# A change to a kernel

A Trainium2 kernel in raw Bass. Each change is traced through the code before it is run; then its result is given, and at the end why.

## The inputs

From the reference program:

~~~python
kernel_name = 'mk_recurrent_d2_jaxref_r8_9d55b3'
~~~

The reference program's inputs, by name, type and shape:

~~~text
L0_attn_x: float32 [1, 2048, 128]
L0_attn_W: float32 [256, 128]
L0_ffn_conv_w: float32 [128, 128, 3]
L0_ffn_conv_b: float32 [128]
L0_ffn_wqkv: float32 [384, 128]
L0_ffn_bqkv: float32 [384]
L0_ffn_wo: float32 [128, 128]
L0_ffn_bo: float32 [128]
L0_ffn_ln1_g: float32 [128]
L0_ffn_ln1_b: float32 [128]
L0_ffn_gate_w: float32 [128, 8]
L0_ffn_gate_b: float32 [8]
L0_ffn_w1: float32 [8, 128, 512]
L0_ffn_b1: float32 [8, 512]
L0_ffn_w2: float32 [8, 512, 128]
L0_ffn_b2: float32 [8, 128]
L0_ffn_ln2_g: float32 [128]
L0_ffn_ln2_b: float32 [128]
L1_attn_w_norm: float32 [128]
L1_attn_W_in: float32 [512, 128]
L1_attn_W_dt: float32 [256, 256]
L1_attn_b_dt: float32 [256]
L1_attn_W_out: float32 [128, 256]
L1_ffn_Wr: float32 [128, 16]
L1_ffn_br: float32 [16]
L1_ffn_W1: float32 [16, 128, 512]
L1_ffn_W3: float32 [16, 128, 512]
L1_ffn_W2: float32 [16, 512, 128]
L1_ffn_gamma: float32 [16, 128]
L1_ffn_beta: float32 [16, 128]
~~~

## The kernel

This version passes the check below. Parts that the changes do not touch are left out, as marked.

~~~python
from contextlib import ExitStack
import concourse.bass as bass
from concourse import mybir
ALU = mybir.AluOpType
ACT = mybir.ActivationFunctionType
AX = mybir.AxisListType
F32 = mybir.dt.float32
BF16 = mybir.dt.bfloat16
U32 = mybir.dt.uint32
P = 128
N = 2048
T = N // P
CH = 512
C = N // CH
TC = CH // P
EPS = 1e-5
H = 16
DH = P // H
PARTS = 3
# ... lines 20 to 22 left out
RING = 4
VW = 32
E0, F0 = 8, 512
E1, F1 = 16, 512
# ... lines 27 to 32 stand in the diff
for _name, _w in (("ident", P), ("conv", 3 * P), ("qkv", 3 * P), ("gru", 2 * P),
                  ("wo", P), ("gate", E0), ("wr", E1), ("win", 2 * INNER), ("wdt", 2 * INNER),
                  ("wout", 2 * P)):
    MATS[_name] = (_at, _at + _w)
    _at += _w
MATS_W = _at
MATS_1 = MATS["gru"][1]
# ... lines 40 to 46 stand in the diff
ROWS = {}
_at = 0
for _name, _w in (("bv", P), ("bo", P), ("ln2_g", P), ("ln2_b", P),
                  ("gate_b", E0), ("br", E1), ("iota", NT)):
# ... lines 51 to 54 left out
PICK = 32
class Chain:
    def __init__(self, eng, sem):
        self.eng, self.sem, self.base, self.n = eng, sem, 0, 0
    def did(self, ins):
        ins.then_inc(self.sem, 1)
        self.n += 1
    def settle(self):
        self.eng.wait_ge(self.sem, self.base + self.n)
    def step(self, ins):
        self.did(ins)
        self.settle()
# ... lines 67 to 72 left out
        self.banks, self.before, at = steps, {}, 0
# ... lines 74 to 77 left out
    def n(self, step, c=None):
        return self.before[step] + (self.banks[step] if c is None else c + 1)
def bank_of(n):
    return (n - 1) % 8
def build(nc, x, mats, cols, rows, b2, gains, pick, tri, w1, w2, w_all, out):
    with ExitStack() as ctx:
        def sb(name, shape, dt=F32):
            return ctx.enter_context(nc.sbuf_tensor(name, shape, dt))
# ... lines 86 to 92 stand in the diff
        big = sb("big", [P, E1 * W_ALL])
        qf = big[:, 0:N]
        kf = big[:, N:2 * N]
        qparts = big[:, 2 * N:4 * N - N // 2].bitcast(BF16).rearrange("p (a n) -> p a n", a=PARTS)
        kparts = big[:, 4 * N - N // 2:5 * N].bitcast(BF16).rearrange("p (a n) -> p a n", a=PARTS)
        q_ring = big[:, 5 * N:7 * N].bitcast(BF16)
        k_ring = big[:, 7 * N:9 * N].bitcast(BF16)
        probs_f = big[:, 9 * N:11 * N]
        probs = probs_f.rearrange("p (s q) -> p s q", s=8)
        V = big[:, 11 * N:12 * N].rearrange("p (t d) -> p t d", t=T)
        Vo = sb("Vo", [P, T * VW + CH])
# ... lines 104 to 106 left out
        ctx_sb = sb("ctx_sb", [P, T, P])
        mat_sb = sb("mat_sb", [P, MATS_W])
        col_sb = sb("col_sb", [P, COLS_W])
# ... lines 110 to 113 left out
        w1_buf = sb("w1_buf", [P, 2, F0])
# ... lines 115 to 128 left out
        x1 = xn
# ... lines 130 to 133 left out
        gate_parts = sb("gate_parts", [P, T, PARTS * PICK], BF16)
# ... lines 135 to 138 left out
        xn2 = xn
        xn2T = tmpT
        hN = ctx_sb
# ... lines 142 to 146 left out
        y1 = xcT[:, :].rearrange("p (t d) -> p t d", t=T)
        y2 = tmpT[:, :].rearrange("p (t d) -> p t d", t=T)
# ... lines 149 to 155 left out
        top_i = sb("top_i", [P, T, 8], U32)
        top_f = sb("top_f", [P, 2, T])
        wgt = sb("wgt", [P, 2, T])
        hot = w2_buf[:, 0, :].rearrange("p (k t e) -> p k t e", k=2, t=T)
        hot_w = sb("hot_w", [P, T, 2 * E1])
        hot_wT = ctx_sb[0:2 * E1, :, :].rearrange("p t d -> p (t d)")
        mask = sb("mask", [P, T, E1], BF16)
        reset = sb("reset", [P, E1, T])
        n_tiles = sb("n_tiles", [P, E1])
        end = sb("end", [P, E1])
# ... lines 166 to 175 stand in the diff
        y_ring = xnT[:, 0:LOOP * P].rearrange("p (s d) -> p s d", s=LOOP)
# ... lines 177 to 184 stand in the diff
            return mat_sb[:, MATS[name][0]:MATS[name][1]]
        def col(name, i=0):
            return col_sb[:, COLS[name][0] + i:COLS[name][0] + i + 1]
        def row(name):
            return row_sb[:, ROWS[name][0]:ROWS[name][1]]
        ident = mat("ident")
# ... lines 191 to 195 left out
        cols_in = sem("cols_in")
# ... lines 197 to 200 left out
        pool_chain = sem("pool_chain")
# ... lines 202 to 246 left out
        zero_out = sem("zero_out")
# ... lines 248 to 255 left out
        te_set = sem("te_set")
        scattered = sem("scattered")
# ... lines 258 to 262 left out
        s_gated = sem("s_gated")
        xt_in = [sem(f"xt_in{i}") for i in range(4)]
        xt_mm = sem("xt_mm")
# ... lines 266 to 269 left out
        gt_mm = sem("gt_mm")
        gt_act = sem("gt_act")
        yt_mm = sem("yt_mm")
        yt_dve = sem("yt_dve")
# ... lines 274 to 279 stand in the diff
        hot_act = sem("hot_act")
        gain_mm = sem("gain_mm")
        mixed = sem("mixed")
        silu1 = sem("silu1")
        done = sem("done")
        e_mm = sem("e_mm")
        e_act = sem("e_act")
# ... lines 287 to 296 left out
        C_MM = Steps(U=C, O=C, Y=C, G=1, p=C, s=2)
# ... lines 298 to 300 left out
        E_MM = Steps(R=C, S=C)
        D_MM = Steps(A=C, L=1, B=C, U=2 * C, K=1, M=2 * C, Z=2 * C, Y=C)
        D_ACT = Steps(A=C, B=C, U=2 * C, M=2 * C, Z=2 * C)
        D_DVE = Steps(L=1, K=1, Y=C)
        H1B, H3B, GB, XB, YB = 0, 2, 4, 5, 6
# ... lines 306 to 310 left out
        def d_free(eng):
            eng.wait_ge(z_used, 2 * C)
        @block.sync
        def _(sp):
# ... lines 315 to 323 left out
            for par in range(2):
                sp.dma_start(w1_buf[:, par, :], w1[par]).then_inc(w1_in[par], 16)
# ... lines 326 to 332 left out
            def load_head(h, landed):
                at = bass.ds((h % RING) * N, N)
                for a in range(PARTS):
# ... lines 336 to 339 left out
                    sp.dma_start(k_ring[rows_a, at],
                                 parts_dram[1, :, bass.ds(h * DH, DH), :]).then_inc(landed, 16)
            def place_maxima(m):
                sp.wait_ge(mt_copied, m + 1)
                at = (m // C % RING) * N + (m % C) * CH
                sp.dma_start(q_ring[MROW:KS, bass.ds(at, CH)], mT[:, :]).then_inc(m_rows, 16)
# ... lines 346 to 364 left out
            sp.wait_ge(o_used, H)
            sp.wait_ge(c_mm, 1)
            for k in range(4):
                w = E1 * W_ALL // 4
                sp.dma_start(big[:, k * w:(k + 1) * w], w_all[:, k * w:(k + 1) * w]).then_inc(wall_in, 16)
            for e in range(2, E0, 2):
                for par in range(2):
                    sp.wait_ge(h_mm, C * FT * (e + par - 1))
                    sp.dma_start(w1_buf[:, par, :], w1[e + par]).then_inc(w1_in[par], 16)
                    sp.wait_ge(y_mm, C * FT * (e + par - 1))
                    sp.dma_start(w2_buf[:, par, :], w2[e + par]).then_inc(w2_in[par], 16)
# ... lines 376 to 400 stand in the diff
                sp.dma_start(xo[:, c * TC:(c + 1) * TC, :], x_sb[:, c * TC:(c + 1) * TC, :]).then_inc(out_done, 16)
            sp.wait_ge(out_done, 16 * C)
        @block.gpsimd
        def _(pool):
            ch = Chain(pool, pool_chain)
            nc.gpsimd.memset(xnT[:, 0:1], 0.0).then_inc(edges_set, 1)
            pool.wait_ge(edges_set, 1)
            nc.gpsimd.memset(xnT[:, N + 1:N + 2], 0.0).then_inc(edges_set, 1)
# ... lines 409 to 414 left out
            ch.step(nc.gpsimd.memset(Vh[:, :, :], 0.0))
            ch.step(nc.gpsimd.memset(Vh[:, :, DH:DH + 1], 1.0))
            nc.gpsimd.memset(gate_parts[:, :, :], 0.0).then_inc(consts_set, 1)
# ... lines 418 to 427 stand in the diff
            def split_maxima(m):
                pool.wait_ge(mx_chunk, m + 1)
                ch.step(nc.gpsimd.tensor_tensor(m_parts[:, 0, :], neg_m[:, :], zeros[:, :], ALU.add))
                ch.step(nc.gpsimd.tensor_tensor(m_rest[:, :], neg_m[:, :], m_parts[:, 0, :], ALU.subtract))
                ch.step(nc.gpsimd.tensor_tensor(m_parts[:, 1, :], m_rest[:, :], zeros[:, :], ALU.add))
                ch.step(nc.gpsimd.tensor_tensor(m_rest[:, :], m_rest[:, :], m_parts[:, 1, :], ALU.subtract))
                nc.gpsimd.tensor_tensor(m_parts[:, 2, :], m_rest[:, :], zeros[:, :], ALU.add).then_inc(mp_ready, 1)
# ... lines 435 to 438 left out
            with pool.Fori(1, C) as m:
# ... lines 440 to 442 left out
            with pool.Fori(0, H - 1) as h:
                with pool.Fori(0, C) as c:
                    m = C * (h + 1) + c
                    ch.at(start + 4 * m)
                    pool.wait_ge(mt_ready, m)
# ... lines 448 to 467 stand in the diff
            act.dma_start(mat_sb[:, P:MATS_1], mats[:, P:MATS_1]).then_inc(mats_in, 16)
            act.dma_start(col_sb[:, :], cols[:, :]).then_inc(cols_in, 16)
            act.dma_start(row_sb[:, :], rows.partition_broadcast(P)).then_inc(rows_in, 16)
# ... lines 471 to 475 left out
            nc.scalar.copy(ident_bf[:, :], ident).then_inc(identb_set, 1)
            for c in range(C):
                n = PA_MM.n("T", c)
                act.wait_ge(pa_mm, n)
                nc.scalar.copy(xnT[:, 1 + c * CH:1 + (c + 1) * CH], PS[:, bank_of(n), :]).then_inc(pa_act, 1)
            act.wait_ge(cols_in, 16)
            for c in range(C):
                n = PA_MM.n("X", c)
                act.wait_ge(pa_mm, n)
                nc.scalar.activation(xcT[:, c * CH:(c + 1) * CH], PS[:, bank_of(n), :], ACT.Identity,
                                     bias=col("conv_b")).then_inc(pa_act, 1)
# ... lines 487 to 495 left out
            for c in range(C):
# ... lines 497 to 499 left out
                nc.scalar.activation(sT[:, at], PS[:, bank_of(n), :], ACT.Relu).then_inc(gru_sig, 1)
                nc.scalar.activation(sig_h[:, at], PS[:, bank_of(n), :], ACT.Sigmoid).then_inc(pa_act, 1)
                n = PA_MM.n("GD", 2 * c + 1)
                act.wait_ge(pa_mm, n)
                nc.scalar.activation(gate_z[:, at], PS[:, bank_of(n), :], ACT.Sigmoid).then_inc(gru_sig, 1)
                nc.scalar.activation(gate_c[:, at], PS[:, bank_of(n), :], ACT.Sigmoid, scale=-1.0).then_inc(pa_act, 1)
            def copy_maxima(m):
# ... lines 507 to 509 left out
                nc.scalar.copy(mT[:, :], PS[0:PARTS * TC, MISC, 0:P // 2].bitcast(BF16)).then_inc(mt_copied, 1)
# ... lines 511 to 517 left out
            def copy_output(h):
# ... lines 519 to 521 left out
                nc.scalar.copy(o_sum[:, :], PS[:, PVB, :]).then_inc(o_copied, 1)
# ... lines 523 to 536 left out
            for c in range(C):
                act.wait_ge(c_mm, C_MM.n("U", c))
                nc.scalar.copy(ctxT[:, c * CH:(c + 1) * CH], PS[:, bank_of(C_MM.n("U", c)), :]).then_inc(c_act, 1)
# ... lines 540 to 543 left out
            for c in range(C):
                act.wait_ge(c_mm, C_MM.n("Y", c))
                nc.scalar.activation(x1T[:, c * CH:(c + 1) * CH], PS[:, bank_of(C_MM.n("Y", c)), :], ACT.Identity,
                                     bias=col("ln1_b"), scale=col("ln1_g")).then_inc(c_act, 1)
            act.wait_ge(probs_exp, 1)
            nc.scalar.activation(gate_p[:, :, :], gate_p[:, :, :], ACT.Exp).then_inc(probs_exp, 1)
            for c in range(C):
                act.wait_ge(c_mm, C_MM.n("p", c))
                nc.scalar.copy(pT[:, c * CH:(c + 1) * CH], PS[0:E0, bank_of(C_MM.n("p", c)), :]).then_inc(c_act, 1)
            for c in range(2):
                act.wait_ge(c_mm, C_MM.n("s", c))
                nc.scalar.copy(p_stack[:, c * 2 * CH:(c + 1) * 2 * CH],
                               PS[0:PARTS * PICK, bank_of(C_MM.n("s", c)), :].bitcast(BF16)).then_inc(c_act, 1)
            def rectify(e, c, f):
# ... lines 558 to 561 left out
                act.nop().then_inc(bias_seen, 1)
                nc.scalar.activation(h_relu[:, f % 2, :], PS[:, HB + f % 2, :], ACT.Relu,
                                     bias=col_sb[:, bass.ds(COLS["b1"][0] + e * FT + f, 1)]).then_inc(h_act, 1)
# ... lines 565 to 567 left out
            with act.Fori(1, E0) as e:
                for c in range(C):
                    for f in range(FT):
                        rectify(e, c, f)
# ... lines 572 to 579 stand in the diff
                    .then_inc(ln_std, 1)
            for c in range(C):
                act.wait_ge(norm2, c + 1)
                nc.scalar.activation(x1[:, c * TC:(c + 1) * TC, :], x1[:, c * TC:(c + 1) * TC, :], ACT.Silu)\
# ... lines 584 to 590 left out
            for c in range(C):
                act.wait_ge(d_mm, D_MM.n("A", c))
                nc.scalar.copy(xn2T[:, c * CH:(c + 1) * CH], PS[:, bank_of(D_MM.n("A", c)), :]).then_inc(d_act, 1)
            act.wait_ge(rms_inv, 1)
            act.wait_ge(norm3, T)
            for t in range(T):
                nc.scalar.activation(hN[:, t, :], xn2[:, t, :], ACT.Copy, scale=rms[:, t:t + 1]).then_inc(h_norm, 1)
            act.wait_ge(route_exp, 1)
            nc.scalar.activation(rp[:, :, :], rp[:, :, :], ACT.Exp).then_inc(route_exp, 1)
            for c in range(C):
                act.wait_ge(d_mm, D_MM.n("B", c))
                nc.scalar.activation(hT[:, c * CH:(c + 1) * CH], PS[:, bank_of(D_MM.n("B", c)), :], ACT.Copy,
                                     scale=col("w_norm")).then_inc(d_act, 1)
# ... lines 604 to 609 left out
            for j in range(2):
                for c in range(C):
                    n = D_MM.n("M", j * C + c)
                    act.wait_ge(d_mm, n)
                    if j:
                        act.wait_ge(te_set, 1)
                    nc.scalar.activation(lam[j][:, c * CH:(c + 1) * CH], PS[:, bank_of(n), :], ACT.Sigmoid,
                                         bias=col("b_dt", j)).then_inc(d_act, 1)
            act.wait_ge(pos_set, 1)
            for j in range(2):
                for c in range(C):
# ... lines 621 to 624 left out
                    nc.scalar.activation(z_tmp[c], PS[:, bank_of(n), :], ACT.Silu).then_inc(d_act, 1)
            def copy_slots(n, k):
                act.wait_ge(xt_mm, n + 1)
                if not (isinstance(n, int) and n < 4):
                    act.wait_ge(g_mm, n - 3)
                nc.scalar.copy(xtT[:, k % 4, :], PS[:, XB, 0:P]).then_inc(xt_act, 1)
# ... lines 631 to 635 left out
            def copy_hidden(n, k):
# ... lines 637 to 639 left out
                nc.scalar.copy(hidT[:, k % 2, :], PS[:, GB, :]).then_inc(gt_act, 1)
            def roots(b, half):
                act.wait_ge(y_var, b + 1)
                at = slice(4 * half, 4 * half + 4)
                nc.scalar.activation(y_rstd[:, at], y_rstd[:, at], ACT.Sqrt).then_inc(y_std, 1)
# ... lines 645 to 666 left out
            for c in range(C):
                act.wait_ge(hot_mm, c + 1)
                nc.scalar.copy(hot_wT[:, c * CH:(c + 1) * CH], PS[0:2 * E1, c, :]).then_inc(hot_act, 1)
# ... lines 670 to 674 left out
        def _(dve):
            ch = Chain(dve, dve_chain)
            v = nc.vector
            def norm_stats(buf, c):
# ... lines 679 to 684 left out
                v.tensor_scalar(rstd[:, c * TC:(c + 1) * TC], moments[:, c * TC:(c + 1) * TC, 1], EPS, None,
                                ALU.add).then_inc(ln_var, 1)
            def norm_apply(out_buf, buf, c, calls, tile_done):
                dve.wait_ge(ln_std, C * calls + c + 1)
                ch.step(v.reciprocal(rstd[:, c * TC:(c + 1) * TC], rstd[:, c * TC:(c + 1) * TC]))
                for t in range(c * TC, (c + 1) * TC):
                    v.tensor_scalar(out_buf[:, t, :], buf[:, t, :], moments[:, t, 0:1], rstd[:, t:t + 1],
                                    ALU.subtract, ALU.mult).then_inc(tile_done, 1)
# ... lines 693 to 709 left out
            for c in range(C):
                n = PA_MM.n("V", c)
                dve.wait_ge(pa_mm, n)
                v.tensor_tensor(V[:, c * TC:(c + 1) * TC, :],
                                PS[:, bank_of(n), :].rearrange("p (t d) -> p t d", t=TC),
                                row("bv").unsqueeze(1).broadcast_to([P, TC, P]), ALU.add).then_inc(pa_dve, 1)
# ... lines 716 to 723 left out
            def maxima(m, c, upto=TC, since=0):
                for j in range(since, upto):
                    if j == 0 and not (isinstance(m, int) and m < 2):
                        dve.wait_ge(mx_chunk, m - 1)
                    for half in range(2):
                        dve.wait_ge(mx_ready, 8 * m + 2 * j + half + 1)
# ... lines 730 to 738 left out
            def normalise(h):
                dve.wait_ge(ot_ready, h + 1)
                o = PS[:, MISC, :].rearrange("p (i c w) -> p i c w", i=TC, c=C)
                inv = o_inv[:, :].rearrange("p (i c) -> p i c", i=TC)
                ch.step(v.reciprocal(inv, o[:, :, :, DH]))
                v.tensor_tensor(ctx_sb[:, :, bass.ds(h * DH, DH)].rearrange("p (c i) d -> p i c d", c=C),
                                o[:, :, :, 0:DH], inv.unsqueeze(3).broadcast_to([P, TC, C, DH]),
# ... lines 746 to 752 stand in the diff
            with dve.Fori(1, H - 2) as h:
                ch.at(start + h)
                m = C * h + C + 1
                maxima(m, 1)
# ... lines 757 to 761 left out
            ch.at(start + H - 2)
            m = C * (H - 1) + 1
# ... lines 764 to 774 left out
            for c in range(C + 1):
                if c < C:
                    n = C_MM.n("O", c)
                    dve.wait_ge(c_mm, n)
                    v.tensor_tensor(chunk(x1, c), PS[:, bank_of(n), :].rearrange("p (t d) -> p t d", t=TC),
                                    bc("bo"), ALU.add).then_inc(c_dve, 1)
# ... lines 781 to 785 left out
            v.tensor_tensor(gate_p[:, :, :], PS[:, bank_of(C_MM.n("G")), 0:T * E0].rearrange("p (t e) -> p t e", e=E0),
                            row("gate_b").unsqueeze(1).broadcast_to([P, T, E0]), ALU.add).then_inc(c_dve, 1)
# ... lines 788 to 794 left out
            v.tensor_tensor(gate_p[:, :, :], gate_p[:, :, :], gate_s[:, :].unsqueeze(2).broadcast_to([P, T, E0]),
                            ALU.mult).then_inc(pp_ready, 1)
# ... lines 797 to 804 left out
            dve.nop().then_inc(pp_ready, 1)
# ... lines 806 to 825 left out
            for c in range(C + 1):
                if c < C:
                    dve.wait_ge(e_act, c + 1)
                    norm_stats(x1, c)
                if c > 0:
# ... lines 831 to 833 left out
                    v.tensor_tensor(chunk(x1, c - 1), chunk(x1, c - 1), bc("ln2_b"), ALU.add).then_inc(norm2, 1)
            for c in range(C):
# ... lines 836 to 838 left out
                v.tensor_tensor(chunk(x1, c), chunk(x1, c),
                                PS[:, bank_of(n + C), :].rearrange("p (t d) -> p t d", t=TC),
                                ALU.mult).then_inc(e_dve, 1)
                dve.wait_ge(e_dve, c + 1)
                v.tensor_tensor(chunk(x_sb, c), chunk(x_sb, c), chunk(x1, c), ALU.add).then_inc(x_ready, 1)
# ... lines 844 to 850 left out
            v.tensor_scalar(rms[:, :], rms[:, :], EPS, None, ALU.add).then_inc(rms_sum, 1)
            dve.wait_ge(rms_root, 1)
            v.reciprocal(rms[:, :], rms[:, :]).then_inc(rms_inv, 1)
# ... lines 854 to 856 left out
            v.tensor_tensor(rp[:, :, :], PS[:, bank_of(D_MM.n("L")), 0:T * E1].rearrange("p (t e) -> p t e", e=E1),
                            row("br").unsqueeze(1).broadcast_to([P, T, E1]), ALU.add).then_inc(d_dve, 1)
# ... lines 859 to 877 left out
                ch.did(v.tensor_tensor(hot[:, k, :, :], row("iota")[:, 0:E1].unsqueeze(1).broadcast_to([P, T, E1]),
                                       over_e(top_f[:, k, :]), ALU.is_equal))
            ch.settle()
            v.tensor_tensor(mask[:, :, :], hot[:, 0, :, :], hot[:, 1, :, :], ALU.add).then_inc(mask_set, 1)
# ... lines 882 to 888 left out
            ch.step(v.tensor_scalar(te_thr[:, :], row("iota")[:, 0:T], float(P), None, ALU.mult))
# ... lines 890 to 893 left out
            ch.step(v.tensor_tensor_scan(end[:, :], reset[:, 0, 1:2].broadcast_to([P, E1]), n_tiles[:, :], 0.0,
                                         ALU.mult, ALU.add))
            ch.step(v.tensor_tensor(upto[:, :, :], upto[:, :, :], tot[:, :, :], ALU.subtract))
            ch.step(v.tensor_tensor(n_tiles[:, :], end[:, :], n_tiles[:, :], ALU.subtract))
            ch.step(v.scalar_tensor_tensor(upto[:, :, :], n_tiles[:, :].unsqueeze(2).broadcast_to([P, E1, T]), float(P),
                                           upto[:, :, :], ALU.mult, ALU.add))
            v.tensor_tensor(place[:, :, :], upto[:, :, :].rearrange("p e t -> p t e"), kb[:, 0, :, :],
                            ALU.add).then_inc(d_dve, 1)
            dve.wait_ge(d_dve, D_DVE.n("K"))
            for k in range(2):
                ch.did(v.tensor_tensor(hot_w[:, :, k * E1:(k + 1) * E1], hot[:, k, :, :], over_e(wgt[:, k, :]), ALU.mult))
            ch.settle()
# ... lines 906 to 918 stand in the diff
                ch.step(v.tensor_tensor_scan(lam[j][:, :], lam[j][:, :], u[j][:, :], 0.0, ALU.mult, ALU.subtract))
            for j in range(2):
                for c in range(C):
                    dve.wait_ge(d_act, D_ACT.n("Z", j * C + c))
                    v.tensor_tensor(lam[j][:, c * CH:(c + 1) * CH], lam[j][:, c * CH:(c + 1) * CH], z_tmp[c],
                                    ALU.mult).then_inc(z_used, 1)
            for c in range(C):
                n = D_MM.n("Y", c)
                dve.wait_ge(d_mm, n)
                v.tensor_tensor(chunk(s1, c), PS[:, bank_of(n), :].rearrange("p (t d) -> p t d", t=TC),
                                chunk(xn2, c), ALU.add).then_inc(d_dve, 1)
            dve.wait_ge(d_dve, D_DVE.n("Y"))
            dve.nop().then_inc(s_gated, C)
# ... lines 932 to 941 stand in the diff
                ch.did(dve.nop())
                ch.step(v.bn_aggr(y_mom[:, k, :], y_st[:, k, :]))
# ... lines 944 to 952 stand in the diff
                ch.settle()
                dve.nop().then_inc(y_norm, 1)
            def experts_dve(b, first, last):
                for k in range(LOOP):
                    n = LOOP * b + k
                    if not (last and k == LOOP - 1):
# ... lines 959 to 972 stand in the diff
                experts_dve(b, False, False)
                assert ch.n == per, ch.n
            ch.at(start + (NT // LOOP - 2) * per)
            experts_dve(NT // LOOP - 1, False, True)
# ... lines 977 to 983 stand in the diff
                ch.did(v.tensor_tensor(chunk(y2, c), chunk(y2, c), g2, ALU.mult))
                ch.settle()
                ch.step(v.tensor_tensor(chunk(y1, c), chunk(y1, c), chunk(y2, c), ALU.add))
                v.tensor_tensor(chunk(y1, c), chunk(y1, c), shift, ALU.add).then_inc(mixed, 1)
            for c in range(C):
                dve.wait_ge(silu1, c + 1)
                ch.step(v.tensor_tensor(chunk(y1, c), chunk(y1, c), chunk(s1, c), ALU.mult))
                v.tensor_tensor(chunk(x_sb, c), chunk(x_sb, c), chunk(y1, c), ALU.add).then_inc(done, 1)
        @block.tensor
        def _(pe):
            pe.wait_ge(ident_in, 16)
            def transposes(c):
                def mms(bank):
                    for i in range(TC):
                        pe.wait_ge(xn_ready, c * TC + i + 1)
                        last = pe.transpose(bank[:, i * P:(i + 1) * P], xn[:, c * TC + i, :], ident)
                    return last
                return mms
            def conv(c):
                def mms(bank):
                    pe.wait_ge(pa_act, min(c + 2, C))
                    for k in range(3):
                        last = pe.matmul(bank, mat("conv")[:, k * P:(k + 1) * P], xnT[:, c * CH + k:c * CH + k + CH],
# ... lines 1007 to 1012 left out
            def values(c):
                def mms(bank):
                    for i in range(TC):
                        t = c * TC + i
                        last = pe.matmul(bank[:, i * P:(i + 1) * P], xcT[:, t * P:(t + 1) * P],
# ... lines 1018 to 1020 left out
            def first(step, c, mms):
                mms(PS[:, bank_of(PA_MM.n(step, c)), :]).then_inc(pa_mm, 1)
# ... lines 1023 to 1053 left out
            def scores_tile(h, k, i):
                if isinstance(h, int) and h == H - 1 and k > 0:
                    pe.wait_ge(exp_done, (h * T + k - 1) * C + i + 1)
                elif isinstance(h, int) and h == H - 1 and i >= 2:
                    pe.wait_ge(mx_used, 2 * T * H)
                elif not (isinstance(h, int) and h == 0 and k == 0 and i < 2):
                    pe.wait_ge(exp_done, (h * T + k) * C + i - 1)
                pe.matmul(PS[:, scores_bank(h, i), :], k_ring[0:KS, bass.ds(slot(h) + k * P, P)],
                          q_ring[0:KS, bass.ds(slot(h) + i * CH, CH)], start=True, stop=True).then_inc(s_ready, 1)
# ... lines 1063 to 1126 left out
            pe.wait_ge(o_used, H - 1)
            turn_output(H - 1, None)
            pe.wait_ge(o_used, H)
            pe.wait_ge(mx_used, 8 * H * C)
            pe.wait_ge(mats2_in, 16)
            pe.wait_ge(small_in, 64)
            def fill(step, c, mms):
                mms(PS[:, bank_of(C_MM.n(step, c)), :]).then_inc(c_mm, 1)
            def turn_tiles(src, ready=None):
                def mms(bank):
                    for i in range(TC):
                        last = pe.transpose(bank[:, i * P:(i + 1) * P], src(i), ident)
# ... lines 1139 to 1142 left out
            for c in range(C):
                def mms(bank):
                    for i in range(TC):
                        at = slice((c * TC + i) * P, (c * TC + i + 1) * P)
                        pe.matmul(bank[:, i * P:(i + 1) * P], ctxT[:, at], mat("wo"), start=True, stop=False)
                        last = pe.matmul(bank[:, i * P:(i + 1) * P], xcT[:, at], ident, start=False, stop=True)
# ... lines 1149 to 1151 left out
            def gate(c):
                pe.wait_ge(c_act, C_ACT.n("Y", c))
                for t in range(c * TC, (c + 1) * TC):
                    last = pe.matmul(PS[:, bank_of(C_MM.n("G")), t * E0:(t + 1) * E0], x1T[:, t * P:(t + 1) * P],
# ... lines 1156 to 1166 left out
            for c in range(C):
                def mms(bank):
                    for i in range(TC):
                        last = pe.transpose(bank[0:E0, i * P:(i + 1) * P], gate_p[:, c * TC + i, :], ident)
# ... lines 1171 to 1174 left out
            for c in range(2):
                def mms(bank):
                    for i in range(2 * TC):
                        last = pe.transpose(bank[0:PARTS * PICK, i * P // 2:(i + 1) * P // 2].bitcast(BF16),
# ... lines 1179 to 1190 left out
            def hidden(e, par, c, f, loads):
                unit = (e * C + c) * FT + f
                if c == 0 and f == 0:
                    pe.wait_ge(w1_in[par], 16 * loads)
# ... lines 1195 to 1200 left out
            def add_up(e, par, c, f, loads, last):
                unit = (e * C + c) * FT + f
                if c == 0 and f == 0:
                    pe.wait_ge(w2_in[par], 16 * loads)
                pe.wait_ge(h_dve, unit + 1)
                pe.matmul(PS[:, c, :], w2_buf[:, par, f * P:(f + 1) * P], h_wt[:, f, :],
                          start=False, stop=last and f == FT - 1).then_inc(y_mm, 1)
            def experts(pair, final):
                per = C * FT
# ... lines 1210 to 1223 left out
            def fill(step, c, mms):
                mms(PS[:, bank_of(E_MM.n(step, c) + C), :]).then_inc(e_mm, 1)
# ... lines 1226 to 1228 left out
                fill("R", c, turn_tiles(lambda i: ctxT[:, (c * TC + i) * P:(c * TC + i + 1) * P]))
            for c in range(C):
                fill("S", c, turn_tiles(lambda i: sT[:, (c * TC + i) * P:(c * TC + i + 1) * P]))
            def fill(step, c, mms):
                mms(PS[:, bank_of(D_MM.n(step, c)), :]).then_inc(d_mm, 1)
            pe.wait_ge(e_act, C)
            pe.wait_ge(e_dve, C)
            def logits(c):
                pe.wait_ge(d_act, D_ACT.n("A", c))
                for t in range(c * TC, (c + 1) * TC):
                    last = pe.matmul(PS[:, bank_of(D_MM.n("L")), t * E1:(t + 1) * E1], xn2T[:, t * P:(t + 1) * P],
# ... lines 1240 to 1267 left out
            for j in range(2):
                for c in range(C):
                    def mms(bank):
                        for i in range(2):
                            at = (i * 2 + j) * P
                            last = pe.matmul(bank, mat("wdt")[:, at:at + P], u[i][:, c * CH:(c + 1) * CH],
# ... lines 1274 to 1285 left out
            for c in range(C):
                def mms(bank):
                    for i in range(TC):
                        at = slice((c * TC + i) * P, (c * TC + i + 1) * P)
                        for j in range(2):
                            last = pe.matmul(bank[:, i * P:(i + 1) * P], lam[j][:, at],
                                             mat("wout")[:, j * P:(j + 1) * P], start=(j == 0), stop=(j == 1))
                    return last
                pe.wait_ge(z_used, C + c + 1)
                pe.wait_ge(d_act, D_ACT.n("Z", c))
                fill("Y", c, mms)
            def expert(n):
                return pe.value_load(te_i[0:1, bass.ds(n, 1)], min_val=0, max_val=E1 - 1)
            def turn_slots(n, k, loads):
# ... lines 1300 to 1306 stand in the diff
                if not (isinstance(n, int) and n < 2):
                    pe.wait_ge(g_dve, n - 1)
                for b, w in ((H1B, 0), (H3B, F1)):
                    mm = pe.matmul(PS[:, b + k % 2, :], xtT[:, k % 4, :], big[:, bass.ds(e * W_ALL + w, F1)],
# ... lines 1311 to 1341 left out
            pe.wait_ge(te_set, 1)
# ... lines 1343 to 1352 left out
            pe.wait_ge(gt_act, NT)
            pe.wait_ge(g_act, NT)
            pe.wait_ge(g_dve, NT)
# ... lines 1356 to 1359 left out
            pe.wait_ge(yt_dve, NT)
            pe.wait_ge(xt_act, NT)
# ... lines 1362 to 1370 left out
def kernel(**inputs):
# ... lines 1372 to 1375 left out
    g = {k: np.asarray(v) for k, v in inputs.items()}
    def tiles(w):
        *lead, k, n = w.shape
        w = w.reshape(*lead, k // P, P, n)
        return np.ascontiguousarray(np.swapaxes(w, -3, -2)).reshape(*lead, P, k // P * n)
    mats = {"gru": g["L0_attn_W"].T, "conv": g["L0_ffn_conv_w"].transpose(1, 2, 0).reshape(P, 3 * P),
            "qkv": g["L0_ffn_wqkv"].T, "ident": np.eye(P, dtype=np.float32), "wo": g["L0_ffn_wo"].T,
            "gate": g["L0_ffn_gate_w"], "wr": g["L1_ffn_Wr"], "win": g["L1_attn_W_in"].T,
            "wdt": tiles(g["L1_attn_W_dt"].T), "wout": tiles(g["L1_attn_W_out"].T)}
    bqkv = g["L0_ffn_bqkv"].reshape(3, P)
# ... lines 1386 to 1392 stand in the diff
    gamma, beta = g["L1_ffn_gamma"], g["L1_ffn_beta"]
    gains = np.zeros((2, E1, 3, P), np.float32)
    gains[0, :, 0], gains[1, :, 1], gains[0, :, 2], gains[1, :, 2] = gamma, gamma, beta, beta
    w_all = np.concatenate([g["L1_ffn_W1"], g["L1_ffn_W3"], tiles(g["L1_ffn_W2"])], axis=2)
    pick = np.zeros((PARTS, PICK, E0, P), np.uint16)
    for e in range(E0):
        pick[:, e, e] = 0x3F80
    arrays = {
        "x": g["L0_attn_x"].reshape(N, P),
        "mats": np.concatenate([mats[k] for k in MATS], axis=1),
        "cols": np.concatenate([cols[k] for k in COLS], axis=1),
# ... lines 1404 to 1420 left out
~~~

## The check

Each version is built for the chip and then run in the instruction-level simulator with its race detector on. The run must end, and the outputs must be finite and agree with the reference within bounds. A version can fail by a data race, a semaphore race, a deadlock, NaN or inf, wrong values, a read of memory that it has not written, or a refusal by the build. The simulator fills memory that was never written with NaN and refuses most reads of bytes that still belong to an earlier tile.

## Change 1, to the kernel above

~~~diff
--- before.py
+++ after.py
@@ -27,6 +27,7 @@
 FT = F0 // P
 LOOP = 8
 NT = LOOP * -(-((2 * N + (P - 1) * E1) // P) // LOOP)
+ROW_W = P + 2
 INNER = 2 * P
 MATS = {}
 _at = 0
@@ -40,7 +41,7 @@
 COLS = {}
 _at = 0
 for _name, _w in (("conv_b", 1), ("bq", 1), ("bk", 1), ("b1", E0 * FT), ("b_dt", 2), ("w_norm", 1),
-                  ("ln1_g", 1), ("ln1_b", 1)):
+                  ("ln1_g", 1), ("ln1_b", 1), ("token", T), ("spare", 1)):
     COLS[_name] = (_at, _at + _w)
     _at += _w
 COLS_W = _at
@@ -86,7 +87,8 @@
         def sem(name):
             return ctx.enter_context(nc.semaphore(name))
         x_sb = sb("x_sb", [P, T, P])
-        xn = sb("xn", [P, T, P])
+        xn_rows = sb("xn_rows", [P, T, ROW_W])
+        xn = xn_rows[:, :, 0:P]
         xnT = sb("xnT", [P, N + 2])
         sT = sb("sT", [P, N])
         xcT = sb("xcT", [P, N])
@@ -166,10 +168,14 @@
         pos = sb("pos", [P, 2, T])
         pos_i = sb("pos_i", [P, 2, T], U32)
         te_thr = sb("te_thr", [P, T])
-        te = sb("te", [1, NT])
+        te = sb("te", [P, NT])
+        other = sb("other", [P, 4])
+        dest_f = sb("dest_f", [P, NT])
+        dest = sb("dest", [P, LOOP], U32)
         te_i = sb("te_i", [1, NT], U32)
-        te_cmp = hN[0:1, 0:NT * E1 // P, :].rearrange("p a b -> p (a b)").rearrange("p (t e) -> p t e", e=E1)
-        xt = w1_buf[:, 0, :].rearrange("p (s d) -> p s d", s=4)
+        te_cmp = hN[:, 0:NT * E1 // P, :].rearrange("p a b -> p (a b)").rearrange("p (t e) -> p t e", e=E1)
+        xt = gate_parts[:, :, :].rearrange("p t w -> p (t w)").bitcast(F32)[:, 0:4 * ROW_W]\
+            .rearrange("p (s w) -> p s w", s=4)
         xtT = w1_buf[:, 1, :].rearrange("p (s d) -> p s d", s=4)
         hid = Vo[:, 0:2 * CH].rearrange("p (s f) -> p s f", s=2)
         hidT = w2_buf
@@ -177,8 +183,10 @@
         y_mom = sb("y_mom", [P, LOOP, 2])
         y_st = sb("y_st", [P, LOOP, 6])
         y_rstd = sb("y_rstd", [P, LOOP])
-        xg_dram = nc.dram_tensor("xg_dram", [NT * P, P], F32, kind="Internal").ap()
-        yg_dram = nc.dram_tensor("yg_dram", [NT * P, P], F32, kind="Internal").ap()
+        FILL = NT // 4
+        empty = ctx_sb[:, :, :].rearrange("p t d -> p (t d)")[:, 0:FILL * ROW_W].rearrange("p (n w) -> p n w", w=ROW_W)
+        xg_dram = nc.dram_tensor("xg_dram", [NT * P, ROW_W], F32, kind="Internal").ap()
+        yt_dram = nc.dram_tensor("yt_dram", [3 * N + P, P], F32, kind="Internal").ap()
         PS = ctx.enter_context(nc.psum_tensor("PS", [P, 8, CH], F32))
         parts_dram = nc.dram_tensor("parts_dram", [2, PARTS, P, N], BF16, kind="Internal").ap()
         def mat(name):
@@ -274,6 +282,8 @@
         y_var = sem("y_var")
         y_std = sem("y_std")
         y_norm = sem("y_norm")
+        other_set = sem("other_set")
+        dest_set = sem("dest_set")
         y_out = sem("y_out")
         rows_back = [sem(f"rows_back{c}") for c in range(C)]
         hot_mm = sem("hot_mm")
@@ -376,25 +386,27 @@
             sp.wait_ge(scattered, 16 * 2 * T)
             def load_tile(n, k):
                 sp.dma_start(xt[:, k, :], xg_dram[bass.ds(n * P, P), :]).then_inc(xt_in[k], 16)
-            def store_tiles(b, half):
-                sp.wait_ge(y_norm, b + 1)
-                sp.dma_start(yg_dram[bass.ds(b * 4 * P, 4 * P), :].rearrange("(t p) d -> p t d", p=P),
-                             y_ring[:, 4 * half:4 * half + 4, :]).then_inc(y_out, 16)
-            d_free(sp)
             for k in range(4):
                 load_tile(k, k)
             for k in range(4):
                 sp.wait_ge(xt_mm, k + 1)
+                sp.wait_ge(dest_set, k + 1)
                 load_tile(4 + k, k)
             with sp.Fori(1, NT // LOOP) as b:
                 for half in range(2):
                     for k in range(4):
                         n = LOOP * b + 4 * half + k
                         sp.wait_ge(xt_mm, n - 3)
+                        sp.wait_ge(dest_set, n - 3)
                         load_tile(n, k)
-                    store_tiles(2 * b - 2 + half, half)
-            for half in range(2):
-                store_tiles(NT // 4 - 2 + half, half)
+            d_free(sp)
+            sp.wait_ge(s_gated, C)
+            sp.wait_ge(y_out, 16 * NT)
+            for c in range(C):
+                for k, y in enumerate((y1, y2)):
+                    at = k * N + c * CH
+                    sp.dma_start(y[:, c * TC:(c + 1) * TC, :],
+                                 yt_dram[at:at + CH, :].rearrange("(t p) d -> p t d", p=P)).then_inc(rows_back[c], 16)
             xo = out.rearrange("(t p) d -> p t d", p=P)
             for c in range(C):
                 sp.wait_ge(done, c + 1)
@@ -418,10 +430,12 @@
             pool.wait_ge(consts_set, 2)
             ch.step(nc.gpsimd.memset(reset[:, :, :], 1.0))
             ch.step(nc.gpsimd.memset(reset[:, :, 0:1], 0.0))
-            ch.step(nc.gpsimd.memset(ctx_sb[:, :, :], 0.0))
-            for k in range(NT // T):
-                pool.dma_start(xg_dram.rearrange("(p n) d -> p (n d)", p=P)[:, k * N:(k + 1) * N],
-                               ctx_sb[:, :, :].rearrange("p t d -> p (t d)")).then_inc(zero_out, 16)
+            ch.step(nc.gpsimd.memset(empty[:, :, :], 0.0))
+            pool.wait_ge(cols_in, 16)
+            ch.step(nc.gpsimd.tensor_copy(empty[:, :, P:P + 1], col("spare").unsqueeze(1).broadcast_to([P, FILL, 1])))
+            for k in range(NT // FILL):
+                pool.dma_start(xg_dram.rearrange("(n p) d -> p n d", p=P)[:, k * FILL:(k + 1) * FILL, :],
+                               empty[:, :, :]).then_inc(zero_out, 16)
             def copy_values(h):
                 pool.wait_ge(consts_set, 1)
                 nc.gpsimd.tensor_copy(Vh[:, :, 0:DH], V[:, :, bass.ds(h * DH, DH)]).then_inc(v_ready, 1)
@@ -448,20 +462,25 @@
                     split_maxima(m)
                 pool.wait_ge(pv_done, (h + 1) * T)
                 copy_values(h + 1)
-            pool.wait_ge(zero_out, 16 * (NT // T))
+            pool_total = start + 4 * C * H
+            pool.wait_ge(zero_out, 16 * (NT // FILL))
             pool.wait_ge(pos_set, 1)
             for t in range(T):
                 for k in range(2):
                     pool.indirect_dma_start(xg_dram[:, :], bass.IndirectOffsetOnAxis(ap=pos_i[:, k, t:t + 1], axis=0),
-                                            xn2[:, t, :], None).then_inc(scattered, 16)
-            d_free(pool)
-            pool.wait_ge(s_gated, C)
-            pool.wait_ge(y_out, 16 * (NT // 4))
-            for t in range(T):
-                for k, y in enumerate((y1, y2)):
-                    pool.indirect_dma_start(y[:, t, :], None, yg_dram[:, :],
-                                            bass.IndirectOffsetOnAxis(ap=pos_i[:, k, t:t + 1], axis=0))\
-                        .then_inc(rows_back[t // TC], 16)
+                                            xn_rows[:, t, :], None).then_inc(scattered, 16)
+            def scatter_outputs(b, half):
+                pool.wait_ge(y_norm, b + 1)
+                ch.did(pool.nop())
+                for k in range(4 * half, 4 * half + 4):
+                    pool.indirect_dma_start(yt_dram[:, :], bass.IndirectOffsetOnAxis(ap=dest[:, k:k + 1], axis=0),
+                                            y_ring[:, k, :], None).then_inc(y_out, 16)
+            scatter_outputs(0, 0)
+            scatter_outputs(1, 1)
+            with pool.Fori(1, NT // LOOP) as b:
+                for half in range(2):
+                    scatter_outputs(2 * b + half, half)
+            pool.wait_ge(pool_chain, pool_total + NT // 4)
         @block.scalar
         def _(act):
             act.dma_start(ident, mats[:, 0:P]).then_inc(ident_in, 16)
@@ -572,8 +591,9 @@
             act.wait_ge(bias_seen, E0 * C * FT)
             for c in range(C):
                 act.wait_ge(e_mm, E_MM.n("R", c))
-                nc.scalar.copy(x1[:, c * TC:(c + 1) * TC, :].rearrange("p t d -> p (t d)"),
-                               PS[:, bank_of(E_MM.n("R", c) + C), :]).then_inc(e_act, 1)
+                nc.scalar.copy(x1[:, c * TC:(c + 1) * TC, :],
+                               PS[:, bank_of(E_MM.n("R", c) + C), :].rearrange("p (t d) -> p t d", t=TC))\
+                    .then_inc(e_act, 1)
             for c in range(C):
                 act.wait_ge(ln_var, 2 * C + c + 1)
                 nc.scalar.activation(rstd[:, c * TC:(c + 1) * TC], rstd[:, c * TC:(c + 1) * TC], ACT.Sqrt)\
@@ -746,7 +766,7 @@
                                 ALU.mult).then_inc(o_used, 1)
             for m in range(C + 1):
                 maxima(m, m % C)
-            dve.wait_ge(zero_out, 16 * (NT // T))
+            dve.wait_ge(zero_out, 16 * (NT // FILL))
             for c in range(C):
                 maxima(C + 1 + c, (c + 1) % C)
             start = ch.total() - 1
@@ -906,13 +926,18 @@
             for k in range(2):
                 ch.step(v.tensor_tensor(hot[:, k, :, :], hot[:, k, :, :], place[:, :, :], ALU.mult))
                 ch.step(v.tensor_reduce(pos[:, k, :], hot[:, k, :, :], AX.X, ALU.add))
+            dve.wait_ge(cols_in, 16)
+            ch.did(v.tensor_copy(xn_rows[:, :, P:P + 1], col_sb[:, COLS["token"][0]:COLS["token"][1]].unsqueeze(2)))
+            ch.did(v.tensor_copy(xn_rows[:, :, P + 1:P + 2], top_f[:, 0, :].unsqueeze(2)))
+            ch.settle()
             v.tensor_copy(pos_i[:, :, :], pos[:, :, :]).then_inc(pos_set, 1)
             dve.wait_ge(d_act, D_ACT.n("B"))
             dve.wait_ge(d_mm, D_MM.n("B"))
-            ch.step(v.tensor_tensor(te_cmp, row("iota")[0:1, :].unsqueeze(2).broadcast_to([1, NT, E1]),
-                                    end[0:1, :].unsqueeze(1).broadcast_to([1, NT, E1]), ALU.is_ge))
+            ch.step(v.tensor_tensor(te_cmp, row("iota").unsqueeze(2).broadcast_to([P, NT, E1]),
+                                    end[:, :].unsqueeze(1).broadcast_to([P, NT, E1]), ALU.is_ge))
             ch.step(v.tensor_reduce(te[:, :], te_cmp, AX.X, ALU.add))
-            v.tensor_scalar(te_i[:, :], te[:, :], float(E1 - 1), None, ALU.min).then_inc(te_set, 1)
+            ch.step(v.tensor_scalar(te[:, :], te[:, :], float(E1 - 1), None, ALU.min))
+            v.tensor_copy(te_i[:, :], te[0:1, :]).then_inc(te_set, 1)
             dve.wait_ge(d_act, D_ACT.n("M"))
             for j in range(2):
                 ch.step(v.scalar_tensor_tensor(u[j][:, :], lam[j][:, :], 1.0, u[j][:, :], ALU.subtract, ALU.mult))
@@ -932,10 +957,17 @@
             def multiply(n, k):
                 dve.wait_ge(g_act, n + 1)
                 v.tensor_tensor(hid[:, k % 2, :], hid[:, k % 2, :], PS[:, H3B + k % 2, :], ALU.mult).then_inc(g_dve, 1)
+            def find_rows(n, k, loads):
+                dve.wait_ge(xt_in[k % 4], 16 * loads)
+                v.tensor_scalar(other[:, k % 4:k % 4 + 1], xt[:, k % 4, P + 1:P + 2], te[:, bass.ds(n, 1)], float(N),
+                                ALU.not_equal, ALU.mult).then_inc(other_set, 1)
+                dve.wait_ge(other_set, n + 1)
+                v.tensor_tensor(dest_f[:, bass.ds(n, 1)], xt[:, k % 4, P:P + 1], other[:, k % 4:k % 4 + 1], ALU.add)\
+                    .then_inc(dest_set, 1)
             def take_output(n, k):
                 dve.wait_ge(yt_mm, n + 1)
                 if k % 4 == 0 and not (isinstance(n, int) and n < LOOP):
-                    dve.wait_ge(y_out, 4 * n - 16)
+                    dve.wait_ge(y_out, 16 * n - 64)
                 v.tensor_copy(y_ring[:, k, :], PS[:, YB + k % 2, 0:P]).then_inc(yt_dve, 1)
                 dve.wait_ge(yt_dve, n + 1)
                 ch.step(v.bn_stats(y_st[:, k, :], y_ring[:, k, :]))
@@ -944,9 +976,12 @@
                 if k % 4 == 3:
                     v.tensor_scalar(y_rstd[:, k - 3:k + 1], y_mom[:, k - 3:k + 1, 1], EPS, None, ALU.add)                        .then_inc(y_var, 1)
             def finish_outputs(b, half):
+                dve.wait_ge(dest_set, 4 * b + 4)
                 dve.wait_ge(y_std, b + 1)
                 at = slice(4 * half, 4 * half + 4)
-                ch.step(v.reciprocal(y_rstd[:, at], y_rstd[:, at]))
+                ch.did(v.reciprocal(y_rstd[:, at], y_rstd[:, at]))
+                ch.did(v.tensor_copy(dest[:, at], dest_f[:, bass.ds(4 * b, 4)]))
+                ch.settle()
                 for k in range(4 * half, 4 * half + 4):
                     ch.did(v.tensor_scalar(y_ring[:, k, :], y_ring[:, k, :], y_mom[:, k, 0:1], y_rstd[:, k:k + 1],
                                            ALU.subtract, ALU.mult))
@@ -959,14 +994,18 @@
                         multiply(n + 1, k + 1)
                     if not (first and k == 0):
                         take_output(n - 1, (k - 1) % LOOP)
+                    if not (last and k >= LOOP - 3):
+                        find_rows(n + 3, k + 3, 2 * b + 1 + (k + 3) // 4)
                     if k == 2 and not first:
                         finish_outputs(2 * b - 1, 1)
                     if k == 6:
                         finish_outputs(2 * b, 0)
             dve.wait_ge(te_set, 1)
+            for k in range(3):
+                find_rows(k, k, 1)
             multiply(0, 0)
             experts_dve(0, True, False)
-            per = LOOP * 3 + 2 * (1 + 4)
+            per = LOOP * 3 + 2 * (2 + 4)
             start = ch.total()
             with dve.Fori(1, NT // LOOP - 1) as b:
                 ch.at(start + (b - 1) * per)
@@ -977,7 +1016,7 @@
             take_output(NT - 1, LOOP - 1)
             finish_outputs(NT // 4 - 1, 1)
             for c in range(C):
-                dve.wait_ge(rows_back[c], 16 * 2 * TC)
+                dve.wait_ge(rows_back[c], 16 * 2)
                 dve.wait_ge(gain_mm, (c + 1) * TC)
                 g1, g2, shift = (PS[:, (c + 1) % 2 * TC:(c + 1) % 2 * TC + TC, i * P:(i + 1) * P] for i in range(3))
                 ch.did(v.tensor_tensor(chunk(y1, c), chunk(y1, c), g1, ALU.mult))
@@ -1300,7 +1339,7 @@
                 pe.wait_ge(xt_in[k % 4], 16 * loads)
                 if not (isinstance(n, int) and n == 0):
                     pe.wait_ge(xt_act, n)
-                pe.transpose(PS[:, XB, 0:P], xt[:, k % 4, :], ident).then_inc(xt_mm, 1)
+                pe.transpose(PS[:, XB, 0:P], xt[:, k % 4, 0:P], ident).then_inc(xt_mm, 1)
             def hidden_slots(n, k):
                 e = expert(n)
                 pe.wait_ge(xt_act, n + 1)
@@ -1386,7 +1425,9 @@
     cols = {"conv_b": g["L0_ffn_conv_b"][:, None], "bq": bqkv[0][:, None], "bk": bqkv[1][:, None],
             "b1": g["L0_ffn_b1"].reshape(E0 * FT, P).T, "b_dt": g["L1_attn_b_dt"].reshape(2, P).T,
             "w_norm": g["L1_attn_w_norm"][:, None], "ln1_g": g["L0_ffn_ln1_g"][:, None],
-            "ln1_b": g["L0_ffn_ln1_b"][:, None]}
+            "ln1_b": g["L0_ffn_ln1_b"][:, None],
+            "token": np.arange(N, dtype=np.float32).reshape(T, P).T,
+            "spare": 2 * N + np.arange(P, dtype=np.float32)[:, None]}
     rows = {"bv": bqkv[2], "bo": g["L0_ffn_bo"],
             "ln2_g": g["L0_ffn_ln2_g"], "ln2_b": g["L0_ffn_ln2_b"], "gate_b": g["L0_ffn_gate_b"],
             "br": g["L1_ffn_br"], "iota": np.arange(NT, dtype=np.float32)}
~~~

### Trace

1. Hunks in order.
 - Constants: `ROW_W`=130; `COLS` gains "token" (16 wide) and "spare" (1).
 - `xn` becomes a view of `xn_rows` [128,16,130].
 - `te` is on all partitions; `other`, `dest_f`, `dest` are new; `te_cmp` covers 128 partitions; `xt` moves from `w1_buf` to `gate_parts`.
 - `empty` is a view of `ctx_sb`; `xg_dram` rows widen to 130; `yt_dram` [6272,128] replaces `yg_dram`.
 - Semaphores `other_set`, `dest_set` are added.
 - sync: loads also wait `dest_set`; stores go; plain loads of `y1`/`y2` come at the end; `d_free` moves.
 - gpsimd: fill of `xg_dram`, wider scatter, `scatter_outputs`, final chain wait.
 - scalar: the R copy becomes 3-D.
 - vector: `zero_out` count, tag columns, `te`, `find_rows`, `y_out` count, `dest` copy, `per`, `rows_back` count.
 - tensor: the transpose reads `xt[:, k % 4, 0:P]`. Host: two new columns.

2. Sizes. (4096+2032)//128 = 47, rounded up to `NT`=48. `FILL`=12, and `empty` needs 12*130=1560 of 2048 floats. `gate_parts` holds 16*96 bf16 = 768 floats, and `xt` needs 520. `te_cmp` takes `hN[:, 0:6, :]` = 768 = 48*16. All fit, and SBUF growth is a few hundred bytes per partition.

3. Fill. Does every byte of an `xg_dram` row exist before a load? The memset gives 0.0, then `tensor_copy(empty[:, :, P:P + 1], col("spare")...)` follows `pool.wait_ge(cols_in, 16)`. Four DMAs of 12 tiles cover 48. Both `zero_out` waits use 16*(48//12)=64, so vector writes to `ctx_sb` and the later scatters come after all four.

4. Tags. `xn_rows` columns 128 and 129 are written by two `ch.did` copies and settled before `pos_set`. The scatters wait for `pos_set`. "token" is t*128+p, and column 129 is the first expert. The written extents match the 130-float source.

5. `te`. Is `end` valid on all partitions? `n_tiles[:, :]` and `end[:, :]` already work over P, and `row("iota")` is broadcast to all partitions. `te_cmp` follows waits on `D_ACT.n("B")` and `D_MM.n("B")`, so readers of `hN` are finished. The clamp is a `ch.step`, then `te_i` is copied from `te[0:1, :]` and raises `te_set`. The wait that guards `lam[1]` still comes after the reduction.

6. Removed `d_free(sp)` before loads. Can scalar write `xtT` in `w1_buf` while an older use lives? `copy_slots` waits `xt_mm`. The tensor engine reaches `turn_slots` after its Y loop, whose last `z_used` wait is `z_used, C + c + 1` = 8 = 2C. Thus `xt_mm` implies the same event. `xt` itself lies in `gate_parts`; its visible uses belong to the gating phase, before `scattered`. Lines 131 to 155 are partly left out, so another view of `gate_parts` cannot be excluded; no printed line makes one.

7. `find_rows` trips. Tiles 0, 1, 2 run with loads=1. At b=0,k=0 tile 3 uses slot 3, loads 1. At b=2,k=5 tile 24 uses slot 0, loads 4+1+2=7=24//4+1. At b=5,k=4 tile 47 uses slot 3, loads 12; k>=5 is skipped. There are 48 calls in all. Each reload waits both `xt_mm, n - 3` and `dest_set, n - 3`, so neither reader loses its bytes and no later load can feed an earlier wait. `other` slot reuse is ordered by the same reload.

8. Deadlock? Vector iteration n waits for load n+3, which needs tile n-1 transposed and `dest_set` n. Multiplying tile n+1 came first in that iteration, so tile n-1 was transposed. `find_rows(n-1)` ran at iteration n-4. The first trip: load 4 needs `dest_set` 1, given before `multiply(0, 0)`. No cycle.

9. Chain counts. Each `take_output` makes 3 and each `finish_outputs` now 2+4, so `per`=24+12=36; the assert holds. On gpsimd, `ch.at(start + 4 * m)` makes `pool_total` the count after 64 maxima; `scatter_outputs` runs 2+10=12 times, and `NT // 4`=12.

10. Ring reuse. `take_output(8)` waits `y_out` >= 64, four indirect DMAs. `finish_outputs(1, 1)` comes later, at k==2, so only call 0 can have contributed: the 64 is exact. For n=12 the wait is 128; call 2 is finished only at k==6. `dest` columns share this protection, since `finish_outputs(b + 2)` follows it. The reciprocal and copy touch different buffers and settle together.

11. Destinations. A slot yields token + N*(first != te): row token or N+token. The two experts of a token differ, so rows 0 to 4095 each get one write. Spare slots yield 4096+p or 6144+p, at most 6271, inside 6272. Within one DMA rows are distinct.

12. Across DMAs, do rows repeat? Two tiles with spare slots on one partition both name 6144+p when neither belongs to expert 0. Four scatters issue without a wait between them, and the Trainium skill's DMA page says two DMAs on one queue are not ordered. These are overlapping unordered writes into dump rows. No printed line reads rows from 4096 upward: the last load is `at + CH` = 4096 at most. Values therefore do not depend on order. Whether a detector resolves the indexed rows is not shown. The kernel's 32 scatters into `xg_dram[:, :]` are likewise unordered with the whole tensor as declared destination, but their actual rows are disjoint, so that does not settle the matter. This remains the real risk.

13. Return. sync waits `y_out` 16*48=768, `s_gated` and `z_used` before loading `y1`, `y2`. Two DMAs per chunk match `rows_back` 16*2. `p t d` with t*128+p matches the token order.

14. Operand forms. `tensor_scalar` takes `te[:, bass.ds(n, 1)]` as a [P,1] pointer and an fp32 immediate; both scalar kinds exist on VectorE. The transpose source starts at multiples of 520 bytes, element aligned. The R copy reads PSUM on ScalarE with matching [128,4,128] shapes. Indirect scatters go from gpsimd.

15. Weighing. Counts, slots, values and bounds close. The riskiest new access is the scatter into `yt_dram`; for live rows it closes by distinct `dest` and `sp.wait_ge(y_out, 16 * NT)`. Only the never-read dump rows overlap, a possible B. The forecast is a pass, with that doubt kept in the number.

Verdict before the run: it passes the check (chance of passing: 60 in 100).

### Result

The version failed with a data race.

~~~text
RaceCondition: Single-core race (core 0)
WRITE(yt_dram) without proper synchronization with prior op WRITE(yt_dram) that updates y_out to 80, but this WRITE only waited on y_out >= 64. Both are SDMA packets (numbered per (queue, engine) ring, over the whole run, in the order their producers registered them): prior is packet #40 on SWDGE queue 0 (qPoolDynamic) engine 3; current is packet #43 on SWDGE queue 0 (qPoolDynamic) engine 3: same ring (engine 3), but no packet from #40 up to (not including) #43 carries DMB or WB, and a bit on the later packet itself orders nothing before it. Remedy: DMB or WB on the earlier packet (or one betw [cut]
Prior Instruction I-684 :  PL DMACopy out=[dt.float32@yt_dram_set:[[128, 6272], [1, 128]]] in=[dt.float32@xnT_set+512:[[2050, 128], [1, 128]], dt.uint32@dest_set+4:[[8, 128], [1, 1]], R[Pool_last_index_682]] queue=qPoolDynamic mode=Copy oob_is_err=True cce_op=AluOpType.bypass single_packet=False ant_dge_precooked=False  update:S[y_out]+=16
Current Instruction I-693 :  PL DMACopy out=[dt.float32@yt_dram_set:[[128, 6272], [1, 128]]] in=[dt.float32@xnT_set+896:[[2050, 128], [1, 128]], dt.uint32@dest_set+7:[[8, 128], [1, 1]], R[Pool_last_index_691]] queue=qPoolDynamic mode=Copy oob_is_err=True cce_op=AluOpType.bypass single_packet=False ant_dge_precooked=False  update:S[y_out]+=16
~~~

## Trying a fix

Step 12 found it: tiles 4 and 7, `dest_set+4` (prior, raising `y_out` to 80) and `dest_set+7` (current, waited 64), share spare rows. Numbering "spare" by tile and partition removes every overlap; ordering the scatters would leave the shared rows.

~~~diff
--- before.py
+++ after.py
@@ -42,5 +42,5 @@
 _at = 0
 for _name, _w in (("conv_b", 1), ("bq", 1), ("bk", 1), ("b1", E0 * FT), ("b_dt", 2), ("w_norm", 1),
-                  ("ln1_g", 1), ("ln1_b", 1), ("token", T), ("spare", 1)):
+                  ("ln1_g", 1), ("ln1_b", 1), ("token", T), ("spare", NT)):
     COLS[_name] = (_at, _at + _w)
     _at += _w
@@ -187,5 +187,5 @@
         empty = ctx_sb[:, :, :].rearrange("p t d -> p (t d)")[:, 0:FILL * ROW_W].rearrange("p (n w) -> p n w", w=ROW_W)
         xg_dram = nc.dram_tensor("xg_dram", [NT * P, ROW_W], F32, kind="Internal").ap()
-        yt_dram = nc.dram_tensor("yt_dram", [3 * N + P, P], F32, kind="Internal").ap()
+        yt_dram = nc.dram_tensor("yt_dram", [3 * N + NT * P, P], F32, kind="Internal").ap()
         PS = ctx.enter_context(nc.psum_tensor("PS", [P, 8, CH], F32))
         parts_dram = nc.dram_tensor("parts_dram", [2, PARTS, P, N], BF16, kind="Internal").ap()
@@ -433,6 +433,9 @@
             ch.step(nc.gpsimd.memset(empty[:, :, :], 0.0))
             pool.wait_ge(cols_in, 16)
-            ch.step(nc.gpsimd.tensor_copy(empty[:, :, P:P + 1], col("spare").unsqueeze(1).broadcast_to([P, FILL, 1])))
             for k in range(NT // FILL):
+                if k:
+                    pool.wait_ge(zero_out, 16 * k)
+                at = COLS["spare"][0] + k * FILL
+                ch.step(nc.gpsimd.tensor_copy(empty[:, :, P:P + 1], col_sb[:, at:at + FILL].unsqueeze(2)))
                 pool.dma_start(xg_dram.rearrange("(n p) d -> p n d", p=P)[:, k * FILL:(k + 1) * FILL, :],
                                empty[:, :, :]).then_inc(zero_out, 16)
@@ -1428,5 +1431,5 @@
             "ln1_b": g["L0_ffn_ln1_b"][:, None],
             "token": np.arange(N, dtype=np.float32).reshape(T, P).T,
-            "spare": 2 * N + np.arange(P, dtype=np.float32)[:, None]}
+            "spare": 2 * N + np.arange(NT * P, dtype=np.float32).reshape(NT, P).T}
     rows = {"bv": bqkv[2], "bo": g["L0_ffn_bo"],
             "ln2_g": g["L0_ffn_ln2_g"], "ln2_b": g["L0_ffn_ln2_b"], "gate_b": g["L0_ffn_gate_b"],
~~~

Spare slots now name 4096 + 128n + p, plus 2048 where `te` is nonzero. Since `te` never falls, a shifted row cannot meet a later unshifted one. The largest row is 12287 of 12288. Each rewrite of `empty` waits for the previous fill DMA. Three more chain steps precede `start`, likely counted by `ch.total()`; `col_sb` grows by 188 bytes per partition. A later race hidden by the first one is the main doubt. Chance of passing: 84 in 100.

The patched version passed the check.

The pass confirms that distinct dump rows close the race with the scatters still unordered among themselves; the patched version was not run on a chip. The patch cures the overlap. It gives up the overlap of the four fill DMAs, since each rewrite of `empty` waits for the DMA before it, and it enlarges `yt_dram` and `col_sb`. That `ch.total()` counts the added steps was a guess at left-out lines.

## Why change 1 failed

The rule that decides the case: writes by two DMAs to the same bytes are not ordered by sharing one queue, and here no wait stands between the two. The message applies it within one ring, and the Trainium skill's DMA page agrees: on one queue an earlier DMA's writes need not have landed before a later DMA's writes. Before the change, each `store_tiles` wrote its own `4 * P` rows of `yg_dram`, so no two stores met.

On a chip (not run) the results should survive: the loads of `yt_dram` stop at row 4095, so only the checker objects.

The trace in hindsight. Step 12 found the overlap and kept it as "the real risk", but weighed it by the wrong test: "No printed line reads rows from 4096 upward", hence "Values therefore do not depend on order". The check fails on a data race whether or not the bytes are read, so that argument protects the chip's results, not the verdict.

Step 12 also said the 32 scatters into `xg_dram[:, :]` do "not settle the matter". Alone they do not, but they do bear on it: the passing kernel issues them with no wait between them, each declaring the whole tensor, and passes. A checker that took the declared extent would have refused them, which leaves one that judges actual rows or one that skips indexed writes. The failure and the pass of the patched version show the first. There, distinct `pos_i` rows were the protection. Applied to `yt_dram`, distinct live rows pass and repeated dump rows race.

Step 15 then ranked the race below a pass. The counts in steps 2, 7, 9 and 10 hold on recount.

To carry over. When padding slots are sent to dump rows by several scatter DMAs with no wait between them, check that the dump rows differ across the DMAs too; that nobody reads them does not keep the race detector quiet.
